# A change to a kernel

A Trainium2 kernel in Tile. Each change is traced through the code before it is run; then its result is given, and at the end why.

## The inputs

The reference program's inputs, by name, type and shape:

~~~text
x: float32 [8, 256, 256]
ctx_1024: float32 [8, 120, 256]
g_xattn: float32 [1]
g_ffn: float32 [1]
L0_xattn_w_q: float32 [256, 1024]
L0_xattn_w_kv: float32 [256, 2048]
L0_xattn_w_out: float32 [1024, 256]
L0_xattn_b_out: float32 [256]
L0_ffn_W1: float32 [8, 1024, 256]
L0_ffn_W2: float32 [8, 256, 1024]
L0_ffn_Wr: float32 [8, 256]
~~~

## The kernel

This version passes the check below. Lines that stand in the diff are not repeated here, as marked.

~~~python
from contextlib import ExitStack
import concourse.bass as bass
import concourse.tile as tile
from concourse import mybir
from concourse.bass import ds, ts
from concourse.masks import make_identity
from concourse._compat import with_exitstack
F32 = mybir.dt.float32
I32 = mybir.dt.int32
AF = mybir.ActivationFunctionType
ALU = mybir.AluOpType
AX = mybir.AxisListType
P = 128
B, N, D = 8, 256, 256
M = 120
HEADS, DH = 16, 64
INNER = HEADS * DH
E, DFF = 8, 1024
T = B * N
NBLK = T // P
GB = 4
GT = GB * P
NG = NBLK // GB
DC = D // P
IC = INNER // P
FC = DFF // P
# ... lines 27 to 35 stand in the diff
@with_exitstack
def tile_gated_xattn_moe(
    ctx: ExitStack,
    tc: tile.TileContext,
    x: bass.AP,
    ctxT: bass.AP,
    g_xattn: bass.AP,
    g_ffn: bass.AP,
    w_q: bass.AP,
    w_kv: bass.AP,
    w_out: bass.AP,
    b_out: bass.AP,
    w1T: bass.AP,
    w2T: bass.AP,
    wrT: bass.AP,
    out: bass.AP,
):
# ... lines 53 to 72 stand in the diff
    wkv_sb = part(6, 0, DC, 2 * INNER)
    wq_sb = part(7, 0, DC, INNER)
    wo_sb = part(7, DC * INNER, IC, D)
    ident = const.tile([P, P], F32, name="ident")
    make_identity(nc, ident)
    eps_t = const.tile([P, 1], F32, name="eps_t")
    nc.vector.memset(eps_t, LN_EPS)
    rank = const.tile([P, E], F32, name="rank")
    for e in range(E):
        nc.vector.memset(rank[:, e : e + 1], float(E - e))
    before = const.tile([P, P], F32, name="before")
    nc.gpsimd.memset(before, 1.0)
    nc.gpsimd.affine_select(
        before, before, [[1, P]], ALU.is_gt, 0.0, base=0, channel_multiplier=-1
    )
    ones = const.tile([P, P], F32, name="ones")
    nc.gpsimd.memset(ones, 1.0)
    tally = const.tile([P, NBLK + 1, E], F32, name="tally")
    nc.vector.memset(tally[:, 0, :], 0.0)
    first_row = const.tile([P, E], F32, name="first_row")
    for e in range(E):
        nc.vector.memset(first_row[:, e : e + 1], float(e * T))
    number = const.tile([P, NBLK], I32, name="number")
    nc.gpsimd.iota(number, [[P, NBLK]], base=0, channel_multiplier=1)
    empty = const.tile([P, XW], F32, name="empty")
    nc.vector.memset(empty, 0.0)
    nc.gpsimd.iota(empty[:, XID : XID + 1].bitcast(I32), [[0, 1]], base=T, channel_multiplier=1)
    wr_sb = const.tile([P, DC, E], F32, name="wr_sb")
    tg = const.tile([P, 2], F32, name="tg")
    bias_sb = const.tile([P, D], F32, name="bias_sb")
    def layer_norm(xb, rows, tag):
        st = small.tile([P, 2, nc.vector.BN_STATS_DIM], F32, tag="st", name=f"st_{tag}")
        mv = small.tile([P, 2, nc.vector.BN_AGGR_DIM], F32, tag="mv", name=f"mv_{tag}")
        for i in range(2):
# ... lines 107 to 114 stand in the diff
                ALU.subtract, ALU.mult,
            )
    def turned(dst, rows, tag):
        tr = ps_tr.tile([P, DC, 2, P], F32, tag="tr", name=f"lnT_{tag}")
        for i in range(2):
            for c in range(DC):
# ... lines 121 to 127 stand in the diff
            for c in range(DC):
                nc.tensor.matmul(
                    lg[:, i, :],
                    lhsT=xn2T[:, c, ts(i, P)],
                    rhs=wr_sb[:, c, :],
                    start=(c == 0),
                    stop=(c == DC - 1),
                )
        def t3(tag):
            return small.tile([P, GB, E], F32, tag=tag, name=f"{tag}_{g}")
        def t2(tag):
            return small.tile([P, GB], F32, tag=tag, name=f"{tag}_{g}")
        def wide(t):
            return t.unsqueeze(2).to_broadcast([P, GB, E])
        rank3 = rank.unsqueeze(1).to_broadcast([P, GB, E])
        def pick(p, which):
            m = t2(f"m{which}")
            nc.vector.tensor_reduce(m, p, AX.X, ALU.max)
            sc = t3(f"sc{which}")
            nc.vector.tensor_tensor(sc, p, wide(m), ALU.is_equal)
            nc.vector.tensor_tensor(sc, sc, rank3, ALU.mult)
            s = t2(f"s{which}")
            nc.vector.tensor_reduce(s, sc, AX.X, ALU.max)
            oh = t3(f"oh{which}")
            nc.vector.tensor_tensor(oh, sc, wide(s), ALU.is_equal)
            return m, oh
        lmax = t2("lmax")
        nc.vector.tensor_reduce(lmax, lg, AX.X, ALU.max)
        p = t3("p")
        nc.vector.tensor_tensor(p, lg, wide(lmax), ALU.subtract)
        nc.scalar.activation(p, p, AF.Exp)
        m1, oh1 = pick(p, 1)
        p2 = t3("p2")
        nc.vector.tensor_scalar(p2, oh1, -2.0, None, ALU.mult)
        nc.vector.tensor_tensor(p2, p2, p, ALU.add)
        m2, oh2 = pick(p2, 2)
        both = t3("both")
        nc.vector.tensor_tensor(both, oh1, oh2, ALU.add)
        for i in range(GB):
            n = g * GB + i
            nc.vector.tensor_tensor(
# ... lines 169 to 175 stand in the diff
        def t2(tag):
            return small.tile([P, GB], F32, tag=tag, name=f"{tag}_{g}")
        def wide(t):
            return t.unsqueeze(2).to_broadcast([P, GB, E])
        pp = ps_mm.tile([P, 512], F32, tag="mm", name=f"pp_{g}")
        nc.tensor.matmul(
            pp[:, : GB * E],
            lhsT=before,
            rhs=both.rearrange("p n e -> p (n e)"),
            start=True,
            stop=False,
        )
        nc.tensor.matmul(
            pp[:, : GB * E],
            lhsT=ones,
            rhs=tally[:, ts(g, GB), :].rearrange("p n e -> p (n e)"),
            start=False,
            stop=True,
        )
        den = t2("den")
        nc.vector.tensor_tensor(den, m1, m2, ALU.add)
        rden = t2("rden")
        nc.vector.reciprocal(rden, den)
        nc.vector.tensor_scalar(rden, rden, tg[:, 1:2], None, ALU.mult)
        nc.vector.tensor_tensor(both, both, p, ALU.mult)
        nc.vector.tensor_tensor(rows[:, :, D : D + E], both, wide(rden), ALU.mult)
        nc.vector.tensor_copy(
            rows[:, :, XID : XID + 1].bitcast(I32), number[:, ts(g, GB)].unsqueeze(2)
        )
        place = t3("place")
# ... lines 206 to 212 stand in the diff
            nc.vector.tensor_tensor(oh, oh, place, ALU.mult)
            slot = small.tile([P, GB], I32, tag=f"slot{which}", name=f"slot{which}_{g}")
            with nc.allow_low_precision("row numbers under 2**24, exact"):
                nc.vector.tensor_reduce(slot, oh, AX.X, ALU.add)
            for i in range(GB):
                send = nc.gpsimd.indirect_dma_start(
                    out=routed[:, :],
                    out_offset=bass.IndirectOffsetOnAxis(ap=slot[:, i : i + 1], axis=0),
                    in_=rows[:, i, :],
                    in_offset=None,
                )
                for other in sends:
# ... lines 225 to 496 stand in the diff
            allow_small_or_imprecise_dtypes=True,
        )
        nc.vector.tensor_scalar(at, at, upto[:, E - 1 : E], None, ALU.add)
        past = small.tile([P, FULLS, E], F32, tag="past", name="past", bufs=1)
        skipped = small.tile([P, FULLS, E], F32, tag="skipped", name="skipped", bufs=1)
        shape = [P, FULLS, E]
        nc.vector.tensor_tensor(
            past,
            upto.unsqueeze(1).to_broadcast(shape),
            at.unsqueeze(2).to_broadcast(shape),
            ALU.is_le,
        )
        nc.vector.tensor_tensor(
            skipped, past, full.unsqueeze(1).to_broadcast(shape), ALU.mult
        )
        expert = row("expert", FULLS)
        nc.vector.tensor_reduce(expert, past, AX.X, ALU.add)
        expert_i = row("expert_i", FULLS, I32)
        nc.vector.tensor_copy(expert_i, expert)
        before_it = row("before_it", FULLS)
        nc.vector.tensor_reduce(before_it, skipped, AX.X, ALU.add)
        nc.vector.tensor_tensor(before_it, at, before_it, ALU.subtract)
        nc.vector.tensor_scalar(before_it, before_it, float(P), None, ALU.mult)
        nc.vector.scalar_tensor_tensor(
            expert, expert, float(T), before_it, ALU.mult, ALU.add
# ... lines 522 to 643 stand in the diff
    import concourse.tile as _tile
    from concourse import mybir as _mybir
    from concourse.bass_utils import run_bass_kernel_spmd as _run
    a = {name: _np.asarray(v) for name, v in inputs.items()}
    laid_out = {
        "x": a["x"].reshape(T, D),
        "ctxT": a["ctx_1024"].reshape(B * M, D).transpose(1, 0),
        "g_xattn": a["g_xattn"],
        "g_ffn": a["g_ffn"],
        "w_q": a["L0_xattn_w_q"],
        "w_kv": a["L0_xattn_w_kv"],
        "w_out": a["L0_xattn_w_out"],
        "b_out": a["L0_xattn_b_out"],
        "w1T": a["L0_ffn_W1"].transpose(0, 2, 1),
        "w2T": a["L0_ffn_W2"].transpose(0, 2, 1),
        "wrT": a["L0_ffn_Wr"].transpose(1, 0),
    }
    nc = _bacc.Bacc("TRN2", target_bir_lowering=False, num_devices=1)
    arrays, args = {}, []
    for name, v in laid_out.items():
        v = _np.ascontiguousarray(v)
        arrays[f"in_{name}_dram"] = v
        args.append(
            nc.dram_tensor(
                f"in_{name}_dram", v.shape, _mybir.dt.from_np(v.dtype), kind="ExternalInput"
            ).ap()
        )
    args.append(
        nc.dram_tensor(
            "out_0_dram", (T, D), _mybir.dt.from_np(_np.dtype("float32")), kind="ExternalOutput"
        ).ap()
    )
    with _tile.TileContext(nc) as tc:
        tile_gated_xattn_moe(tc, *args)
    r = _run(nc, [arrays], core_ids=[0])
    return r.results[0]["out_0_dram"].reshape(B, N, D)
~~~

## The check

Each version is built for the chip and then run in the instruction-level simulator with its race detector on. The run must end, and the outputs must be finite and agree with the reference within bounds. A version can fail by a data race, a semaphore race, a deadlock, NaN or inf, wrong values, a read of memory that it has not written, or a refusal by the build. The simulator fills memory that was never written with NaN and refuses most reads of bytes that still belong to an earlier tile. Tile gives a tile its slot at its first write; tiles of one tag take their slots in the order in which the code first writes them, while other ready work may be reordered; a deadlock over slots is found when the kernel is built.

## Change 1, to the kernel above

~~~diff
--- before.py
+++ after.py
@@ -27,9 +27,9 @@
 XW = 272
 XID = D + E
 SLAB = 2 * D * DFF // P
-LASTS = E
-FULLS = 2 * NBLK - 1
-SURE = FULLS - (E - 1)
+FULLS = 29
+SURE = 16
+SPARE = 9
 NOWHERE = E * T
 LN_EPS = 1e-5
 QK_SCALE = DH**-0.5
@@ -53,20 +53,25 @@
     nc = tc.nc
     const = ctx.enter_context(tc.tile_pool(name="const", bufs=1))
     small = ctx.enter_context(tc.tile_pool(name="small", bufs=2))
-    ps_big = ctx.enter_context(
-        tc.tile_pool(name="ps_big", bufs=2, space=bass.MemoryType.PSUM)
-    )
+    late = ctx.enter_context(tc.tile_pool(name="late", bufs=1))
+    fp = ctx.enter_context(tc.tile_pool(name="ffn", bufs=2))
     ps_tr = ctx.enter_context(
         tc.tile_pool(name="ps_tr", bufs=2, space=bass.MemoryType.PSUM)
     )
-    ps_mm = ctx.enter_context(
-        tc.tile_pool(name="ps_mm", bufs=2, space=bass.MemoryType.PSUM)
+    attention = ExitStack()
+    ap = attention.enter_context(tc.tile_pool(name="attn", bufs=2))
+    ps_big = attention.enter_context(
+        tc.tile_pool(name="ps_big", bufs=1, space=bass.MemoryType.PSUM)
+    )
+    ps_mm = attention.enter_context(
+        tc.tile_pool(name="ps_mm", bufs=4, space=bass.MemoryType.PSUM)
     )
     routed = tc.dram_tile([E * T + P, XW], F32, name="routed")
     acc = tc.dram_tile([T + P, D], F32, name="acc")
     w_sb = const.tile([P, E, SLAB], F32, name="w_sb")
     def part(e, off, a, b):
         return w_sb[:, e, ds(off, a * b)].rearrange("p (a b) -> p a b", b=b)
+    oT_sb = [part(3, i * IC * N, IC, N) for i in range(2)]
     v_sb = [w_sb[:M, 4, ts(i, INNER)] for i in range(2)]
     pT_sb = part(4, 2 * INNER, 8, N)[:M]
     qT_sb = [part(5, i * IC * N, IC, N) for i in range(2)]
@@ -107,8 +112,8 @@
             nc.vector.bn_stats(st[:, i, :], xb[:, i, :])
             nc.vector.bn_aggr(mv[:, i, :], st[:, i, :])
         rstd = small.tile([P, 2], F32, tag="rstd", name=f"rstd_{tag}")
-        nc.scalar.activation(rstd, mv[:, :, 1], AF.Ln, bias=eps_t)
-        nc.scalar.activation(rstd, rstd, AF.Exp, scale=-0.5)
+        nc.scalar.activation(rstd, mv[:, :, 1], AF.Sqrt, bias=eps_t)
+        nc.vector.reciprocal(rstd, rstd)
         for i in range(2):
             nc.vector.tensor_scalar(
                 rows[i], xb[:, i, :], mv[:, i, 0:1], rstd[:, i : i + 1],
@@ -121,7 +126,8 @@
                 nc.tensor.transpose(tr[:, c, i, :], rows[i][:, ts(c, P)], ident)
         nc.vector.tensor_copy(dst, tr.rearrange("p c n t -> p c (n t)"))
     sends = []
-    def router(g, xn2T):
+    firsts = []
+    def router(g, xn2T, ps_mm):
         pl = ps_mm.tile([P, 512], F32, tag="mm", name=f"pl_{g}")
         lg = pl[:, : GB * E].rearrange("p (n e) -> p n e", e=E)
         for i in range(GB):
@@ -169,7 +175,21 @@
                 tally[:, n + 1, :], tally[:, n, :], both[:, i, :], ALU.add
             )
         return oh1, oh2, both, p, m1, m2
-    def places(g, rows, picked):
+    base = const.tile([P, E], F32, name="base")
+    def count(n, pool):
+        pc = pool.tile([P, 512], F32, tag="mm", name=f"pc_{n}")
+        nc.tensor.matmul(
+            pc[:, :E], lhsT=ones, rhs=tally[:, n, :], start=True, stop=True
+        )
+        return pc[:, :E]
+    bump = const.tile([P, E], F32, name="bump")
+    def fill_firsts():
+        nc.vector.tensor_scalar(
+            bump, count((NG - 1) * GB, ps_mm), -1.0, float(P), ALU.mult, ALU.add
+        )
+        nc.vector.tensor_scalar(bump, bump, 0.0, None, ALU.max)
+        nc.vector.tensor_tensor(base, bump, first_row, ALU.add)
+    def places(g, rows, picked, ps_mm):
         oh1, oh2, both, p, m1, m2 = picked
         def t3(tag):
             return small.tile([P, GB, E], F32, tag=tag, name=f"{tag}_{g}")
@@ -206,7 +226,7 @@
         nc.vector.tensor_tensor(
             place,
             pp[:, : GB * E].rearrange("p (n e) -> p n e", e=E),
-            first_row.unsqueeze(1).to_broadcast([P, GB, E]),
+            (first_row if g < NG - 1 else base).unsqueeze(1).to_broadcast([P, GB, E]),
             ALU.add,
         )
         for which, oh in enumerate((oh1, oh2)):
@@ -225,272 +245,282 @@
                     tc.declare_no_dep(
                         send.ins, other.ins, reason="each row of a list is sent once"
                     )
+                for first in firsts:
+                    tc.declare_no_dep(
+                        send.ins, first.ins, reason="rows behind those of the first tiles"
+                    )
                 sends.append(send)
-    with tc.tile_pool(name="attn", bufs=2) as ap:
-        ctxT_sb = ap.tile([P, DC, B * M], F32, name="ctxT_sb", bufs=1)
-        x_v = x.rearrange("(n p) d -> p n d", p=P)
-        acc_v = acc[:T, :].rearrange("(n p) d -> p n d", p=P)
-        ctx_v = ctxT.rearrange("(c p) t -> p c t", p=P)
-        wkv_v = w_kv.rearrange("(c p) f -> p c f", p=P)
-        wq_v = w_q.rearrange("(c p) f -> p c f", p=P)
-        HI = INNER // 2
-        def load_x(b):
-            xb = ap.tile([P, 2, D], F32, tag="x", name=f"x_{b}", bufs=4)
-            nc.sync.dma_start(xb, x_v[:, ts(b, 2), :])
-            return xb
-        def load_expert(e):
-            nc.sync.dma_start(
-                part(e, 0, DC, DFF), w1T[e].rearrange("(c p) f -> p c f", p=P)
-            )
-            nc.sync.dma_start(
-                part(e, DC * DFF, FC, D), w2T[e].rearrange("(c p) d -> p c d", p=P)
-            )
-        for i, src in enumerate((g_xattn, g_ffn)):
-            nc.gpsimd.dma_start(tg[:, i : i + 1], src.partition_broadcast(P))
-        nc.gpsimd.dma_start(bias_sb, b_out.partition_broadcast(P))
-        nc.gpsimd.dma_start(wr_sb, wrT.rearrange("(c p) e -> p c e", p=P))
-        xs = {}
-        nc.sync.dma_start(ctxT_sb[:, :, : 2 * M], ctx_v[:, :, : 2 * M])
-        xs[0] = load_x(0)
-        nc.scalar.dma_start(wkv_sb[:, :, :HI], wkv_v[:, :, :HI])
-        for h in range(2):
-            nc.sync.dma_start(wq_sb[:, :, ts(h, HI)], wq_v[:, :, ts(h, HI)])
-        for h in range(1, 4):
-            nc.scalar.dma_start(wkv_sb[:, :, ts(h, HI)], wkv_v[:, :, ts(h, HI)])
-        nc.sync.dma_start(ctxT_sb[:, :, 2 * M :], ctx_v[:, :, 2 * M :])
-        for b in range(1, 4):
-            xs[b] = load_x(b)
-        nc.sync.dma_start(wo_sb, w_out.rearrange("(c p) d -> p c d", p=P))
-        for e in range(E):
-            nc.sync.dma_start(
-                routed[ts(e, T), :].rearrange("(n p) w -> p n w", p=P),
-                empty.unsqueeze(1).to_broadcast([P, NBLK, XW]),
-            )
-        nc.sync.dma_start(routed[ds(NOWHERE, P), :], empty)
-        nc.sync.dma_start(acc[ds(T, P), :], empty[:, :D])
-        for e in range(4):
-            load_expert(e)
-        nc.scalar.activation(tg, tg, AF.Tanh)
-        nc.vector.tensor_scalar(bias_sb, bias_sb, tg[:, 0:1], None, ALU.mult)
-        def norm_x(b):
-            xn = [
-                ap.tile([P, D], F32, tag="xn", name=f"xn_{b}_{i}", bufs=2) for i in range(2)
-            ]
-            layer_norm(xs[b], xn, f"a{b}")
-            nc.gpsimd.tensor_tensor(
-                xs[b], xs[b], bias_sb.unsqueeze(1).to_broadcast([P, 2, D]), ALU.add
-            )
-            return xn
-        kTs = {}
-        def project_k(b, h):
-            if h == 0:
-                kTs[b] = ap.tile([P, IC, M], F32, tag="kT", name=f"kT_{b}")
-            pk = ps_mm.tile([P, 512], F32, tag="mm", name=f"pk_{b}_{h}")
-            for i in range(4):
-                for c in range(DC):
-                    nc.tensor.matmul(
-                        pk[:, ts(i, M)],
-                        lhsT=wkv_sb[:, c, ts(4 * h + i, P)],
-                        rhs=ctxT_sb[:, c, ts(b, M)],
-                        start=(c == 0),
-                        stop=(c == DC - 1),
-                    )
-            nc.vector.tensor_copy(
-                kTs[b][:, ts(h, 4), :].rearrange("p c m -> p (c m)"), pk[:, : 4 * M]
-            )
-        def project_q(b, xnT, h):
-            pq = ps_mm.tile([P, 2, N], F32, tag="mm", name=f"pq_{b}_{h}")
-            for i in range(2):
-                for c in range(DC):
-                    nc.tensor.matmul(
-                        pq[:, i, :],
-                        lhsT=wq_sb[:, c, ts(2 * h + i, P)],
-                        rhs=xnT[:, c, :],
-                        start=(c == 0),
-                        stop=(c == DC - 1),
-                    )
-            nc.scalar.copy(qT_sb[b % 2][:, ts(h, 2), :], pq)
-        def project_v(b, j):
-            pv = ps_mm.tile([P, 512], F32, tag="mm", name=f"pv_{b}_{j}")
+    ctxT_sb = ap.tile([P, DC, B * M], F32, name="ctxT_sb", bufs=1)
+    x_v = x.rearrange("(n p) d -> p n d", p=P)
+    acc_v = acc[:T, :].rearrange("(n p) d -> p n d", p=P)
+    ctx_v = ctxT.rearrange("(c p) t -> p c t", p=P)
+    wkv_v = w_kv.rearrange("(c p) f -> p c f", p=P)
+    wq_v = w_q.rearrange("(c p) f -> p c f", p=P)
+    HI = INNER // 2
+    def load_x(b):
+        xb = late.tile([P, 2, D], F32, tag="x", name=f"x_{b}", bufs=4)
+        nc.sync.dma_start(xb, x_v[:, ts(b, 2), :])
+        return xb
+    def load_expert(e):
+        nc.sync.dma_start(
+            part(e, 0, DC, DFF), w1T[e].rearrange("(c p) f -> p c f", p=P)
+        )
+        nc.sync.dma_start(
+            part(e, DC * DFF, FC, D), w2T[e].rearrange("(c p) d -> p c d", p=P)
+        )
+    for i, src in enumerate((g_xattn, g_ffn)):
+        nc.gpsimd.dma_start(tg[:, i : i + 1], src.partition_broadcast(P))
+    nc.gpsimd.dma_start(bias_sb, b_out.partition_broadcast(P))
+    nc.gpsimd.dma_start(wr_sb, wrT.rearrange("(c p) e -> p c e", p=P))
+    xs = {}
+    nc.sync.dma_start(ctxT_sb[:, :, : 2 * M], ctx_v[:, :, : 2 * M])
+    xs[0] = load_x(0)
+    nc.scalar.dma_start(wkv_sb[:, :, :HI], wkv_v[:, :, :HI])
+    for h in range(2):
+        nc.sync.dma_start(wq_sb[:, :, ts(h, HI)], wq_v[:, :, ts(h, HI)])
+    for h in range(1, 4):
+        nc.scalar.dma_start(wkv_sb[:, :, ts(h, HI)], wkv_v[:, :, ts(h, HI)])
+    nc.sync.dma_start(ctxT_sb[:, :, 2 * M :], ctx_v[:, :, 2 * M :])
+    for b in range(1, 4):
+        xs[b] = load_x(b)
+    nc.sync.dma_start(wo_sb, w_out.rearrange("(c p) d -> p c d", p=P))
+    for e in range(E):
+        nc.sync.dma_start(
+            routed[ts(e, T), :].rearrange("(n p) w -> p n w", p=P),
+            empty.unsqueeze(1).to_broadcast([P, NBLK, XW]),
+        )
+    nc.sync.dma_start(routed[ds(NOWHERE, P), :], empty)
+    nc.sync.dma_start(acc[ds(T, P), :], empty[:, :D])
+    for e in range(3):
+        load_expert(e)
+    nc.scalar.activation(tg, tg, AF.Tanh)
+    nc.vector.tensor_scalar(bias_sb, bias_sb, tg[:, 0:1], None, ALU.mult)
+    def norm_x(b):
+        xn = [
+            ap.tile([P, D], F32, tag="xn", name=f"xn_{b}_{i}", bufs=2) for i in range(2)
+        ]
+        layer_norm(xs[b], xn, f"a{b}")
+        nc.gpsimd.tensor_tensor(
+            xs[b], xs[b], bias_sb.unsqueeze(1).to_broadcast([P, 2, D]), ALU.add
+        )
+        return xn
+    kTs = {}
+    def project_k(b, h):
+        if h == 0:
+            kTs[b] = ap.tile([P, IC, M], F32, tag="kT", name=f"kT_{b}")
+        pk = ps_mm.tile([P, 512], F32, tag="mm", name=f"pk_{b}_{h}")
+        for i in range(4):
             for c in range(DC):
                 nc.tensor.matmul(
-                    pv[:M, :],
-                    lhsT=ctxT_sb[:, c, ts(b, M)],
-                    rhs=wkv_sb[:, c, ds(INNER + j * 512, 512)],
+                    pk[:, ts(i, M)],
+                    lhsT=wkv_sb[:, c, ts(4 * h + i, P)],
+                    rhs=ctxT_sb[:, c, ts(b, M)],
                     start=(c == 0),
                     stop=(c == DC - 1),
                 )
-            nc.scalar.copy(v_sb[b % 2][:, ts(j, 512)], pv[:M, :])
-        def scores(u):
-            b, o, nb = u
-            qT, kT = qT_sb[b % 2], kTs[b]
-            psc = ps_big.tile([P, 2, 512], F32, tag="big", name=f"psc_{b}_{o}_{nb}")
+        nc.vector.tensor_copy(
+            kTs[b][:, ts(h, 4), :].rearrange("p c m -> p (c m)"), pk[:, : 4 * M]
+        )
+    def project_q(b, xnT, h):
+        pq = ps_mm.tile([P, 2, N], F32, tag="mm", name=f"pq_{b}_{h}")
+        for i in range(2):
+            for c in range(DC):
+                nc.tensor.matmul(
+                    pq[:, i, :],
+                    lhsT=wq_sb[:, c, ts(2 * h + i, P)],
+                    rhs=xnT[:, c, :],
+                    start=(c == 0),
+                    stop=(c == DC - 1),
+                )
+        nc.scalar.copy(qT_sb[b % 2][:, ts(h, 2), :], pq)
+    def project_v(b, j):
+        pv = ps_mm.tile([P, 512], F32, tag="mm", name=f"pv_{b}_{j}")
+        for c in range(DC):
+            nc.tensor.matmul(
+                pv[:M, :],
+                lhsT=ctxT_sb[:, c, ts(b, M)],
+                rhs=wkv_sb[:, c, ds(INNER + j * 512, 512)],
+                start=(c == 0),
+                stop=(c == DC - 1),
+            )
+        nc.scalar.copy(v_sb[b % 2][:, ts(j, 512)], pv[:M, :])
+    def scores(u):
+        b, o, nb = u
+        qT, kT = qT_sb[b % 2], kTs[b]
+        psc = ps_big.tile([P, 2, 512], F32, tag="big", name=f"psc_{b}_{o}_{nb}")
+        for i in range(4):
+            for j in range(2):
+                nc.tensor.matmul(
+                    psc[:, j, ts(i, M)],
+                    lhsT=qT[ts(j, DH), 4 * o + i, ts(nb, P)],
+                    rhs=kT[ts(j, DH), 4 * o + i, :],
+                    start=True,
+                    stop=True,
+                )
+        mx = small.tile([P, 8], F32, tag="mx", name=f"mx_{b}_{o}_{nb}")
+        nc.vector.tensor_reduce(
+            mx.rearrange("p (j i) -> p j i", i=4),
+            psc[:, :, : 4 * M].rearrange("p j (i m) -> p j i m", m=M),
+            AX.X,
+            ALU.max,
+        )
+        nc.vector.tensor_scalar(mx, mx, -QK_SCALE, None, ALU.mult)
+        pr = ap.tile([P, 8, M], F32, tag="pr", name=f"pr_{b}_{o}_{nb}", bufs=3)
+        sm = small.tile([P, 8], F32, tag="sm", name=f"sm_{b}_{o}_{nb}")
+        for j in range(2):
             for i in range(4):
+                h = 4 * j + i
+                nc.scalar.activation(
+                    pr[:, h, :], psc[:, j, ts(i, M)], AF.Exp,
+                    bias=mx[:, h : h + 1], scale=QK_SCALE,
+                    accum_out=sm[:, h : h + 1],
+                )
+        nc.vector.reciprocal(sm, sm)
+        nc.vector.tensor_tensor(
+            pr, pr, sm.unsqueeze(2).to_broadcast([P, 8, M]), ALU.mult
+        )
+        return pr
+    def turn_pr(u, pr):
+        b, o, nb = u
+        for j in range(2):
+            tr = ps_tr.tile([P, 4, P], F32, tag="tr", name=f"tr_{b}_{o}_{nb}_{j}")
+            for i in range(4):
+                nc.tensor.transpose(tr[:M, i, :], pr[:, 4 * j + i, :], ident)
+            nc.scalar.copy(pT_sb[:, ts(j, 4), ts(nb, P)], tr[:M, :, :])
+    def weigh(b, o, ps_mm):
+        for h in range(2):
+            po = ps_mm.tile([P, 2, N], F32, tag="mm", name=f"po_{b}_{o}_{h}")
+            for k in range(2):
+                i = 2 * h + k
                 for j in range(2):
                     nc.tensor.matmul(
-                        psc[:, j, ts(i, M)],
-                        lhsT=qT[ts(j, DH), 4 * o + i, ts(nb, P)],
-                        rhs=kT[ts(j, DH), 4 * o + i, :],
+                        po[ts(j, DH), k, :],
+                        lhsT=v_sb[b % 2][:, ts(2 * (4 * o + i) + j, DH)],
+                        rhs=pT_sb[:, 4 * j + i, :],
                         start=True,
                         stop=True,
                     )
-            mx = small.tile([P, 8], F32, tag="mx", name=f"mx_{b}_{o}_{nb}")
-            nc.vector.tensor_reduce(
-                mx.rearrange("p (j i) -> p j i", i=4),
-                psc[:, :, : 4 * M].rearrange("p j (i m) -> p j i m", m=M),
-                AX.X,
-                ALU.max,
-            )
-            nc.vector.tensor_scalar(mx, mx, -QK_SCALE, None, ALU.mult)
-            pr = ap.tile([P, 8, M], F32, tag="pr", name=f"pr_{b}_{o}_{nb}", bufs=3)
-            sm = small.tile([P, 8], F32, tag="sm", name=f"sm_{b}_{o}_{nb}")
-            for j in range(2):
-                for i in range(4):
-                    h = 4 * j + i
-                    nc.scalar.activation(
-                        pr[:, h, :], psc[:, j, ts(i, M)], AF.Exp,
-                        bias=mx[:, h : h + 1], scale=QK_SCALE,
-                        accum_out=sm[:, h : h + 1],
-                    )
-            nc.vector.reciprocal(sm, sm)
-            nc.vector.tensor_tensor(
-                pr, pr, sm.unsqueeze(2).to_broadcast([P, 8, M]), ALU.mult
-            )
-            return pr
-        oTs = {}
-        def values(u, pr):
-            b, o, nb = u
-            for j in range(2):
-                tr = ps_tr.tile([P, 4, P], F32, tag="tr", name=f"tr_{b}_{o}_{nb}_{j}")
-                for i in range(4):
-                    nc.tensor.transpose(tr[:M, i, :], pr[:, 4 * j + i, :], ident)
-                nc.scalar.copy(pT_sb[:, ts(j, 4), ts(nb, P)], tr[:M, :, :])
-            if nb == 0:
-                return
-            if o == 0:
-                oTs[b] = ap.tile([P, IC, N], F32, tag="oT", name=f"oT_{b}", bufs=1)
-            for h in range(2):
-                po = ps_mm.tile([P, 2, N], F32, tag="mm", name=f"po_{b}_{o}_{h}")
-                for k in range(2):
-                    i = 2 * h + k
-                    for j in range(2):
-                        nc.tensor.matmul(
-                            po[ts(j, DH), k, :],
-                            lhsT=v_sb[b % 2][:, ts(2 * (4 * o + i) + j, DH)],
-                            rhs=pT_sb[:, 4 * j + i, :],
-                            start=True,
-                            stop=True,
-                        )
-                nc.vector.tensor_copy(oTs[b][:, ds(4 * o + 2 * h, 2), :], po)
-        groups = {}
-        def wide_out(b, k):
-            pw = ps_mm.tile([P, 512], F32, tag="mm", name=f"pw_{b}_{k}")
-            for ci in range(IC):
-                nc.tensor.matmul(
-                    pw[:, :D],
-                    lhsT=oTs[b][:, ci, ts(k, P)],
-                    rhs=wo_sb[:, ci, :],
-                    start=(ci == 0),
-                    stop=(ci == IC - 1),
-                )
-            nc.vector.scalar_tensor_tensor(
-                xs[b][:, k, :], pw[:, :D], tg[:, 0:1], xs[b][:, k, :], ALU.mult, ALU.add
-            )
-        def norm_y(b):
-            g, i = b // 2, b % 2
-            nc.sync.dma_start(acc_v[:, ts(b, 2), :], xs[b])
-            if i == 0:
-                rows = ap.tile([P, GB, XW], F32, tag="rows", name=f"rows_{g}", bufs=1)
-                nc.gpsimd.memset(rows[:, :, XID + 1 :], 0.0)
-                xn2T = ap.tile([P, DC, GT], F32, tag="xn2T", name=f"xn2T_{g}", bufs=1)
-                groups[g] = rows, xn2T
-            rows, _ = groups[g]
-            layer_norm(xs[b], [rows[:, 2 * i + k, :D] for k in range(2)], f"f{b}")
-        def turn_y(b):
-            g, i = b // 2, b % 2
-            rows, xn2T = groups[g]
-            turned(xn2T[:, :, ts(i, N)], [rows[:, 2 * i + k, :D] for k in range(2)], f"f{b}")
-        units = [(b, o, nb) for b in range(B) for o in range(2) for nb in range(2)]
-        picked = {}
-        with tc.manual_schedule(engines={mybir.EngineType.PE}):
-            xns = norm_x(0)
-            for h in range(2):
-                project_k(0, h)
-            xnT = ap.tile([P, DC, N], F32, tag="xnT", name="xnT_0")
-            turned(xnT, xns, "a0")
-            for h in range(4):
-                project_q(0, xnT, h)
-            prs = {0: scores(units[0])}
-            for j in range(2):
-                project_v(0, j)
-            xns = norm_x(1)
-            for s, (b, o, nb) in enumerate(units):
-                k = 2 * o + nb
-                if s + 1 < len(units):
-                    prs[s + 1] = scores(units[s + 1])
-                n = b + 1
-                if n < B:
-                    if k == 0:
-                        xnT = ap.tile([P, DC, N], F32, tag="xnT", name=f"xnT_{n}")
-                        turned(xnT, xns, f"a{n}")
-                        project_q(n, xnT, 0)
-                        project_k(n, 0)
-                    elif k == 1:
-                        project_q(n, xnT, 1)
-                    elif k == 2:
-                        project_q(n, xnT, 2)
-                        project_k(n, 1)
-                        project_v(n, 0)
-                    else:
-                        project_q(n, xnT, 3)
-                        project_v(n, 1)
-                if b > 0:
-                    if k < 2:
-                        wide_out(b - 1, k)
-                    if k == 1:
-                        norm_y(b - 1)
-                    if k == 3:
-                        turn_y(b - 1)
-                if k == 0 and b > 1 and b % 2 == 1:
-                    g = b // 2 - 1
-                    picked[g] = router(g, groups[g][1])
-                if k == 1 and b > 1 and b % 2 == 1:
-                    g = b // 2 - 1
-                    places(g, groups[g][0], picked[g])
-                if k == 2 and b + 2 < B:
-                    if b + 2 >= 4:
-                        xs[b + 2] = load_x(b + 2)
-                    xns = norm_x(b + 2)
-                values((b, o, nb), prs.pop(s))
-            for k in range(2):
-                wide_out(B - 1, k)
-            norm_y(B - 1)
-            turn_y(B - 1)
-            g = NG - 1
-            picked[g] = router(g, groups[g][1])
-            places(g, groups[g][0], picked[g])
-        for e in (6, 4, 5, 7):
-            load_expert(e)
-    with tc.tile_pool(name="ffn", bufs=2, reuse_waits="tile") as fp:
-        def row(tag, n, dtype=F32):
-            return small.tile([P, n], dtype, tag=tag, name=tag, bufs=1)
-        pc = ps_mm.tile([P, 512], F32, tag="mm", name="pc")
-        nc.tensor.matmul(
-            pc[:, :E], lhsT=ones, rhs=tally[:, NBLK, :], start=True, stop=True
-        )
+            nc.vector.tensor_copy(oT_sb[b % 2][:, ds(4 * o + 2 * h, 2), :], po)
+    groups = {}
+    def wide_out(b, k, ps_mm):
+        pw = ps_mm.tile([P, 512], F32, tag="mm", name=f"pw_{b}_{k}")
+        for ci in range(IC):
+            nc.tensor.matmul(
+                pw[:, :D],
+                lhsT=oT_sb[b % 2][:, ci, ts(k, P)],
+                rhs=wo_sb[:, ci, :],
+                start=(ci == 0),
+                stop=(ci == IC - 1),
+            )
+        nc.vector.scalar_tensor_tensor(
+            xs[b][:, k, :], pw[:, :D], tg[:, 0:1], xs[b][:, k, :], ALU.mult, ALU.add
+        )
+    def norm_y(b):
+        g, i = b // 2, b % 2
+        nc.sync.dma_start(acc_v[:, ts(b, 2), :], xs[b])
+        if i == 0:
+            rows = late.tile([P, GB, XW], F32, tag="rows", name=f"rows_{g}")
+            nc.gpsimd.memset(rows[:, :, XID + 1 :], 0.0)
+            xn2T = late.tile([P, DC, GT], F32, tag="xn2T", name=f"xn2T_{g}")
+            groups[g] = rows, xn2T
+        rows, _ = groups[g]
+        layer_norm(xs[b], [rows[:, 2 * i + k, :D] for k in range(2)], f"f{b}")
+    def turn_y(b):
+        g, i = b // 2, b % 2
+        rows, xn2T = groups[g]
+        turned(xn2T[:, :, ts(i, N)], [rows[:, 2 * i + k, :D] for k in range(2)], f"f{b}")
+    units = [(b, o, nb) for b in range(B) for o in range(2) for nb in range(2)]
+    picked = {}
+    manual = ctx.enter_context(tc.manual_schedule(engines={mybir.EngineType.PE}))
+    xns = norm_x(0)
+    for h in range(2):
+        project_k(0, h)
+    xnTs = {}
+    def turn_x(b):
+        xnTs[b] = ap.tile([P, DC, N], F32, tag="xnT", name=f"xnT_{b}")
+        turned(xnTs[b], xns, f"a{b}")
+    turn_x(0)
+    for h in range(2):
+        project_q(0, xnTs[0], h)
+    prs = {0: scores(units[0])}
+    for h in range(2, 4):
+        project_q(0, xnTs[0], h)
+    for j in range(2):
+        project_v(0, j)
+    xns = norm_x(1)
+    turn_x(1)
+    for s, (b, o, nb) in enumerate(units):
+        k = 2 * o + nb
+        n = b + 1
+        g = b // 2 - 1
+        routing = b > 1 and b % 2 == 1
+        if s + 1 < len(units):
+            prs[s + 1] = scores(units[s + 1])
+        if k == 0 and b > 0:
+            weigh(b - 1, 1, ps_mm)
+        if k == 2:
+            weigh(b, 0, ps_mm)
+        if k == 0 and routing:
+            picked[g] = router(g, groups[g][1], ps_mm)
+        if n < B:
+            project_q(n, xnTs[n], k)
+            if k == 0:
+                project_k(n, 0)
+            elif k == 1:
+                project_v(n, 0)
+            elif k == 3:
+                project_k(n, 1)
+                project_v(n, 1)
+        if k == 3 and n == B - 1:
+            load_expert(6)
+        if b > 0:
+            if k == 1 or k == 2:
+                wide_out(b - 1, k - 1, ps_mm)
+            if k == 2:
+                norm_y(b - 1)
+            if k == 3:
+                turn_y(b - 1)
+        if k == 1 and routing:
+            places(g, groups[g][0], picked[g], ps_mm)
+            if g == NG - 2:
+                fill_firsts()
+        if k == 2 and b + 2 < B:
+            if b + 2 >= 4:
+                xs[b + 2] = load_x(b + 2)
+            xns = norm_x(b + 2)
+        if k == 3 and b + 2 < B:
+            turn_x(b + 2)
+        turn_pr((b, o, nb), prs.pop(s))
+    attention.close()
+    fw = ctx.enter_context(tc.tile_pool(name="fw", bufs=2, reuse_waits="tile"))
+    ps_ph = ctx.enter_context(
+        tc.tile_pool(name="ps_ph", bufs=2, space=bass.MemoryType.PSUM, reuse_waits="tile")
+    )
+    ps_py = ctx.enter_context(
+        tc.tile_pool(name="ps_py", bufs=2, space=bass.MemoryType.PSUM, reuse_waits="tile")
+    )
+    def row(tag, n, dtype=F32):
+        return small.tile([P, n], dtype, tag=tag, name=tag, bufs=1)
+    def table():
         tiles_i = row("tiles_i", E, I32)
-        nc.vector.tensor_scalar(tiles_i, pc[:, :E], float(P - 1), None, ALU.add)
+        nc.vector.scalar_tensor_tensor(
+            tiles_i, count(NBLK, ps_py), -1.0, bump, ALU.add, ALU.add
+        )
         nc.vector.tensor_scalar(tiles_i, tiles_i, 7, None, ALU.arith_shift_right)
         full = row("full", E)
         nc.vector.tensor_scalar(full, tiles_i, -1.0, 0.0, ALU.add, ALU.max)
+        behind = row("behind", E)
+        nc.vector.tensor_scalar(behind, first_row, float(P), None, ALU.add)
         last_row = row("last_row", E, I32)
         nc.vector.scalar_tensor_tensor(
-            last_row, full, float(P), first_row, ALU.mult, ALU.add
+            last_row, full, float(P), behind, ALU.mult, ALU.add
         )
         upto = row("upto", E)
         one8 = row("one8", E)
         nc.vector.memset(one8, 1.0)
         nc.vector.tensor_tensor_scan(upto, one8, full, 0.0, ALU.mult, ALU.add)
+        total_i = row("total_i", 1, I32)
+        nc.vector.tensor_copy(total_i, upto[:, E - 1 : E])
         at = row("at", FULLS)
         nc.gpsimd.iota(
             at, [[1, FULLS]], base=-FULLS, channel_multiplier=0,
@@ -522,122 +552,172 @@
         )
         used = row("used", FULLS)
         nc.vector.tensor_scalar(used, at, 0.0, None, ALU.is_ge)
-        nc.vector.tensor_scalar(expert, expert, float(-NOWHERE), None, ALU.add)
+        nc.vector.tensor_scalar(expert, expert, float(P - NOWHERE), None, ALU.add)
         nc.vector.tensor_tensor(expert, expert, used, ALU.mult)
         full_row = row("full_row", FULLS, I32)
         nc.vector.tensor_scalar(full_row, expert, float(NOWHERE), None, ALU.add)
-        def load(i):
-            xt = fp.tile([P, XW], F32, tag="xt", name=f"xt_{i}", bufs=6)
-            if i < LASTS:
-                start = nc.sync.value_load(
-                    last_row[0:1, i : i + 1], min_val=0, max_val=NOWHERE - P
+        return last_row, expert_i, full_row, total_i
+    tables = []
+    spare = None
+    def take(pool, shape, tag, name, **kw):
+        if spare is None:
+            return pool.tile(shape, F32, tag=tag, name=name, **kw)
+        if tag not in spare:
+            spare[tag] = pool.tile(shape, F32, tag=tag, name=name, **kw)
+        return spare[tag]
+    def load(t):
+        kind, i = t
+        xt = take(fp, [P, XW], "xt", f"xt_{kind}{i}", bufs=6)
+        if kind == "first":
+            firsts.append(nc.sync.dma_start(xt, routed[ds(i * T, P), :]))
+            return xt
+        last_row, _, full_row, _ = tables[0]
+        if kind == "last":
+            start = nc.sync.value_load(
+                last_row[0:1, i : i + 1], min_val=0, max_val=NOWHERE - P
+            )
+        else:
+            start = nc.sync.value_load(
+                full_row[0:1, i : i + 1], min_val=0, max_val=NOWHERE
+            )
+        nc.sync.dma_start(xt, routed[ds(start, P), :])
+        return xt
+    def weights(t, xt):
+        kind, i = t
+        if kind != "full":
+            return (
+                part(i, 0, DC, DFF),
+                part(i, DC * DFF, FC, D),
+                xt[:, D + i : D + i + 1],
+            )
+        expert_i = tables[0][1]
+        e = nc.vector.value_load(expert_i[0:1, i : i + 1], min_val=0, max_val=E - 1)
+        w1 = take(fw, [P, DC, DFF], "w1", f"w1_{i}")
+        nc.vector.tensor_copy(
+            w1.rearrange("p c f -> p (c f)"),
+            w_sb[:, ds(e, 1), : DC * DFF].rearrange("p e f -> p (e f)"),
+        )
+        w2 = take(fw, [P, FC, D], "w2", f"w2_{i}")
+        nc.vector.tensor_copy(
+            w2.rearrange("p c d -> p (c d)"),
+            w_sb[:, ds(e, 1), DC * DFF :].rearrange("p e f -> p (e f)"),
+        )
+        gate = take(fp, [P, 1], "gate", f"gate_{i}", bufs=4)
+        nc.vector.tensor_copy(gate, xt[:, D : D + E][:, ds(e, 1)])
+        return w1, w2, gate
+    def turn(t, xt):
+        tr = take(ps_tr, [P, DC, P], "tr", f"xtT_{t[0]}{t[1]}")
+        for c in range(DC):
+            nc.tensor.transpose(tr[:, c, :], xt[:, ts(c, P)], ident)
+        xT = take(fp, [P, DC, P], "xT", f"xT_{t[0]}{t[1]}", bufs=3)
+        nc.vector.tensor_copy(xT, tr)
+        return xT
+    def up(t, xT, w1):
+        ph = take(ps_ph, [P, FC, P], "ph", f"ph_{t[0]}{t[1]}")
+        for f in range(FC):
+            for c in range(DC):
+                nc.tensor.matmul(
+                    ph[:, f, :],
+                    lhsT=w1[:, c, ts(f, P)],
+                    rhs=xT[:, c, :],
+                    start=(c == 0),
+                    stop=(c == DC - 1),
                 )
-            else:
-                j = i - LASTS
-                start = nc.sync.value_load(
-                    full_row[0:1, j : j + 1], min_val=0, max_val=NOWHERE
-                )
-            nc.sync.dma_start(xt, routed[ds(start, P), :])
-            return xt
-        def weights(i, xt):
-            if i < LASTS:
-                return (
-                    part(i, 0, DC, DFF),
-                    part(i, DC * DFF, FC, D),
-                    xt[:, D + i : D + i + 1],
-                )
-            j = i - LASTS
-            e = nc.vector.value_load(expert_i[0:1, j : j + 1], min_val=0, max_val=E - 1)
-            w1 = fp.tile([P, DC, DFF], F32, tag="w1", name=f"w1_{i}")
-            nc.vector.tensor_copy(
-                w1.rearrange("p c f -> p (c f)"),
-                w_sb[:, ds(e, 1), : DC * DFF].rearrange("p e f -> p (e f)"),
-            )
-            w2 = fp.tile([P, FC, D], F32, tag="w2", name=f"w2_{i}")
-            nc.vector.tensor_copy(
-                w2.rearrange("p c d -> p (c d)"),
-                w_sb[:, ds(e, 1), DC * DFF :].rearrange("p e f -> p (e f)"),
-            )
-            gate = fp.tile([P, 1], F32, tag="gate", name=f"gate_{i}", bufs=4)
-            nc.vector.tensor_copy(gate, xt[:, D : D + E][:, ds(e, 1)])
-            return w1, w2, gate
-        def turn(i, xt):
-            tr = ps_tr.tile([P, DC, P], F32, tag="tr", name=f"xtT_{i}")
-            for c in range(DC):
-                nc.tensor.transpose(tr[:, c, :], xt[:, ts(c, P)], ident)
-            xT = fp.tile([P, DC, P], F32, tag="xT", name=f"xT_{i}", bufs=3)
-            nc.vector.tensor_copy(xT, tr)
-            return xT
-        def up(i, xT, w1):
-            ph = ps_big.tile([P, FC, P], F32, tag="big", name=f"ph_{i}")
-            for f in range(FC):
-                for c in range(DC):
-                    nc.tensor.matmul(
-                        ph[:, f, :],
-                        lhsT=w1[:, c, ts(f, P)],
-                        rhs=xT[:, c, :],
-                        start=(c == 0),
-                        stop=(c == DC - 1),
-                    )
-            hT = fp.tile([P, FC, P], F32, tag="hT", name=f"hT_{i}")
-            nc.scalar.activation(hT, ph, AF.Silu)
-            return hT
-        last_add = []
-        def down(i, hT, w2, gate, xt):
-            py = ps_mm.tile([P, 512], F32, tag="mm", name=f"py_{i}")
-            for f in range(FC):
-                nc.tensor.matmul(
-                    py[:, :D],
-                    lhsT=hT[:, f, :],
-                    rhs=w2[:, f, :],
-                    start=(f == 0),
-                    stop=(f == FC - 1),
-                )
-            y = fp.tile([P, D], F32, tag="y", name=f"y_{i}", bufs=3)
-            nc.vector.tensor_scalar(y, py[:, :D], gate, None, ALU.mult)
-            sure = i >= N_TILES - SURE
-            add = nc.gpsimd.indirect_dma_start(
-                out=out[:, :] if sure else acc[:, :],
-                out_offset=bass.IndirectOffsetOnAxis(
-                    ap=xt[:, XID : XID + 1].bitcast(I32), axis=0
+        hT = take(fp, [P, FC, P], "hT", f"hT_{t[0]}{t[1]}")
+        nc.scalar.activation(hT, ph, AF.Silu)
+        return hT
+    last_add = []
+    def down(t, hT, w2, gate, xt):
+        py = take(ps_py, [P, 512], "mm", f"py_{t[0]}{t[1]}")
+        for f in range(FC):
+            nc.tensor.matmul(
+                py[:, :D],
+                lhsT=hT[:, f, :],
+                rhs=w2[:, f, :],
+                start=(f == 0),
+                stop=(f == FC - 1),
+            )
+        y = take(fp, [P, D], "y", f"y_{t[0]}{t[1]}", bufs=3)
+        nc.vector.tensor_scalar(y, py[:, :D], gate, None, ALU.mult)
+        sure = t[0] == "full" and t[1] >= FULLS - SURE
+        add = nc.gpsimd.indirect_dma_start(
+            out=out[:, :] if sure else acc[:, :],
+            out_offset=bass.IndirectOffsetOnAxis(
+                ap=xt[:, XID : XID + 1].bitcast(I32), axis=0
+            ),
+            in_=y,
+            in_offset=None,
+            compute_op=ALU.add,
+        )
+        if last_add:
+            tc.add_manual_dep(
+                add.ins,
+                last_add[-1].ins.name,
+                mybir.DependencyInfo(
+                    mybir.DependencyClass.Sync, mybir.DependencyReason.DATA
                 ),
-                in_=y,
-                in_offset=None,
-                compute_op=ALU.add,
-            )
-            if last_add:
-                tc.add_manual_dep(
-                    add.ins,
-                    last_add[-1].ins.name,
-                    mybir.DependencyInfo(
-                        mybir.DependencyClass.Sync, mybir.DependencyReason.DATA
-                    ),
-                    reason="sums of one token",
-                )
-            last_add.append(add)
-            if i == N_TILES - SURE - 1:
-                move = nc.sync.dma_start(out, acc[:T, :])
-                last_add.append(move)
-        N_TILES = LASTS + FULLS
-        AHEAD = 4
-        xts = {i: load(i) for i in range(AHEAD)}
-        ready, pending = {}, None
-        with tc.manual_schedule(engines={mybir.EngineType.PE}):
-            for i in range(N_TILES):
-                if i == 0:
-                    ready[0] = (turn(0, xts[0]), weights(0, xts[0]))
-                if i + AHEAD < N_TILES:
-                    xts[i + AHEAD] = load(i + AHEAD)
-                xT, (w1, w2, gate) = ready.pop(i)
-                if i + 1 < N_TILES:
-                    nxt = xts[i + 1]
-                    w = weights(i + 1, nxt)
-                    ready[i + 1] = (turn(i + 1, nxt), w)
-                hT = up(i, xT, w1)
-                if pending is not None:
-                    down(*pending)
-                pending = (i, hT, w2, gate, xts.pop(i))
-            down(*pending)
+                reason="sums of one token",
+            )
+        last_add.append(add)
+        if t == ("full", FULLS - SURE - 1):
+            move = nc.sync.dma_start(out, acc[:T, :])
+            last_add.append(move)
+    state = {"ready": None, "pending": None}
+    def open_tile(t, xt):
+        state["ready"] = (t, xt, weights(t, xt), turn(t, xt))
+    def close_tile():
+        if state["pending"] is not None:
+            down(*state["pending"])
+            state["pending"] = None
+    def go_up():
+        t, xt, (w1, w2, gate), xT = state["ready"]
+        hT = up(t, xT, w1)
+        return t, hT, w2, gate, xt
+    order = [("first", e) for e in (0, 1, 2, 6, 3, 4, 5, 7)]
+    order += [("last", e) for e in range(E)]
+    order += [("full", j) for j in range(SPARE, FULLS)]
+    AHEAD = 4
+    xts = {i: load(order[i]) for i in range(AHEAD)}
+    load_expert(5)
+    open_tile(order[0], xts[0])
+    g = NG - 1
+    for i, t in enumerate(order):
+        if i == 16:
+            total_i = tables[0][3]
+            total = nc.values_load(total_i[0:1, 0:1], min_val=0, max_val=FULLS)
+            with tc.If(total > FULLS - SPARE):
+                spare = {}
+                for j in range(SPARE):
+                    tj = ("full", j)
+                    xt = load(tj)
+                    w1, w2, gate = weights(tj, xt)
+                    hT = up(tj, turn(tj, xt), w1)
+                    down(tj, hT, w2, gate, xt)
+                spare = None
+        new = go_up()
+        if i + AHEAD < len(order):
+            if i + AHEAD == 8:
+                tables.append(table())
+            xts[i + AHEAD] = load(order[i + AHEAD])
+        if i + 1 < len(order):
+            open_tile(order[i + 1], xts[i + 1])
+        if i == 0:
+            weigh(B - 1, 1, ps_py)
+            load_expert(4)
+        close_tile()
+        state["pending"] = new
+        if i == 1:
+            for k in range(2):
+                wide_out(B - 1, k, ps_py)
+            norm_y(B - 1)
+            load_expert(3)
+            load_expert(7)
+        if i == 2:
+            turn_y(B - 1)
+            picked[g] = router(g, groups[g][1], ps_py)
+        if i == 3:
+            places(g, groups[g][0], picked[g], ps_py)
+    close_tile()
 def kernel(**inputs):
     import numpy as _np
     import concourse.bacc as _bacc
~~~

### Trace

**Step 1. Hunks in order.**
- Constants: `FULLS = 29`, `SURE = 16`, new `SPARE = 9`; `LASTS` is gone.
- Pools: new `late`, `fp` now opened at the top, `attention` ExitStack; `ps_big` bufs 1, `ps_mm` bufs 4; `oT_sb` moves into slab 3.
- Layer norm: Ln and Exp become Sqrt and a reciprocal.
- Routing: `firsts`, `base`, `bump`, `count`, `fill_firsts`; `router` and `places` take a pool; group 3 uses `base`; a second `declare_no_dep`.
- Attention: dedented; `weigh` split from `turn_pr`; projections re-timed; expert loads moved; the last router runs inside the expert loop.
- Expert phase: pools `fw`, `ps_ph`, `ps_py`; tiles "first", "last", "full"; nine spare tiles under `tc.If`.

**Step 2. PSUM.** Attention: `ps_tr` has 2 slots of 2*2*128*4 = 2048 B (2 banks), `ps_big` one slot of 4096 B (2 banks), `ps_mm` 4 banks, making 8. Later: `ps_tr` 2, `ps_ph` 2 x 4096 B (4 banks), `ps_py` 2, again 8. `attention.close()` closes ps_mm, ps_big and attn, the top of the pool stack, before the new pools open. It fits exactly.

**Step 3. SBUF in bytes per partition.** w_sb 8*4096*4 = 131072. Other const, padded to 32: 1536 (ident, before, ones) + 544 tally + 1088 empty + 1024 bias + 64 wr + 64 number + 192 (eps, rank, first_row, tg, base, bump) = 4512.

late: 8192 + 4352 + 4096 = 16640. fp: xt 6528, gate 128, xT 3072, hT 8192, y 3072 = 20992. attn: ctxT 7680, xn 2048, kT 7680, pr 11520, xnT 4096 = 33024; fw is 32768, so attn is the peak.

small: eight t3 tags 2048, seven t2 tags 448, slots 128, st/mv/rstd/mx/sm 384, rows 192+32+128+640, past and skipped 1856, total 5856. Sum 212096 against about 212,800 (about 208 KiB). It fits with about 700 B left, given that the Trainium skill's SBUF page puts usable space at about 208 KiB; the margin is a small risk.

**Step 4. Are q and k projected before scores reads them?** Startup: `project_q` h 0, 1 write chunks 0..3, then `scores(units[0])` reads chunks 0..3. In batch b at k=3, `scores` for (n,0,0) is issued before `project_q(n, ., 3)`; it reads chunks 0..3, written at k=0 and 1, and kT chunks from `project_k(n, 0)` at k=0. At k=1 of the next batch o=1 needs chunks 4..7, projected at k=2 and 3. Every read has its writer.

**Step 5. v, pT, oT.** `weigh(b, 0)` at k=2 follows `turn_pr` of (b,0,1) at k=1 and precedes that of (b,1,0). `weigh(b-1, 1)` at k=0 precedes `turn_pr` of (b,0,0), and precedes `project_v(n, 0)` at k=1, which overwrites the same parity. `wide_out(b-1)` at k=1 and 2 reads the other oT parity from `weigh(b, 0)`. Consistent.

**Step 6. Slabs and expert loads.** Slabs 0..2 hold nothing else. Slab 6 (wkv) is loaded at b=6, k=3 after `project_v(7,1)`, its last reader. Slab 5 (qT) loads after all scores; slab 4 (v, pT) after `weigh(B-1,1)`; slabs 3 and 7 (oT, wq, wo) after both `wide_out`. `up` of expert 3 is at i=4, traced after its load at i=1. Tile orders these overlaps.

**Step 7. Rotations.** rows_3 is first written at b=7, k=2; `places(2)` read rows_2 at k=1. xs[4] loads at b=2, k=2, when xs[0] ended at b=1, k=2. xnT_2 at b=0, k=3 replaces xnT_0, which is finished. With one `big` slot, `scores(s+1)` waits only for vector and scalar readers of the previous one, not for later PE work. No slot cycle shows.

**Step 8. Does group 3 write rows that the first tiles read?** `fill_firsts` runs at b=7, k=1 after `router(2)` wrote tally[:,12]. bump = max(128 - c, 0). Group 3 places are at least e*T + bump + c, hence at least e*T + 128. The firsts read `routed[ds(i * T, P), :]`, rows below that. All eight firsts are traced by i=3, before `places(3)`, so every send sees them. The dropped dependencies join disjoint rows. If c < 128 the hole keeps `empty` rows: gate 0, ids T+p.

**Step 9. The table.** `table()` runs at i=4, after `router(3)` at i=2 wrote tally[:,16]. tiles_i = (count - 1 + bump) >> 7; for L=500, 499>>7 = 3, full = 2, last_row = e*T + 384, correct. At L=2048: full 14, last_row e*T+1920, maximum 16256 = NOWHERE - P. `count` is one PSUM input beside SBUF `bump`, legal. The expression `float(P - NOWHERE)` adds the first tile's 128 to each full row. Total is at least 32 - 16 = 16, so j >= 13 has at >= 0 and holds real tokens only; `SURE` holds. Two experts of 2048 give 28, under 29.

**Step 10. acc order.** `norm_y(7)` writes acc rows 1792..2047 after `down(0)`, whose ids are tokens of batches 0..5 or padding. Tokens of batches 6 and 7 appear first in last and full tiles. The move to `out` follows full 12; spares 0..8 come earlier and add to acc.

**Step 11. The conditional block.** j=8 is used when total >= 21, matching `total > FULLS - SPARE`. Slots before it: xt 15..19 hold five of six, the spare takes the sixth; w1_9 holds one of two, the spare the other; hT 15 one of two; gate and xT have room. Each spare tag takes one tile, reused for j = 0..8, and is free afterwards for xt 20, w1_10 and hT 16. No slot deadlock.

Is the manual dependency of `down(15)` on an add inside the block safe when the branch is skipped? Nothing printed shows how that edge is lowered. The accesses to acc carry the same order, and Tile schedules the block as a unit. It stays a residual risk.

**Step 12. Layer norm.** Sqrt(var + eps) then vector `reciprocal` gives rstd; the ScalarE page recommends this pair's engines, and its measured sqrt error (58 ULP) is small.

**Step 13. Weighing.** No certain fault emerged. Remaining risks are the SBUF margin of about 700 B and the dependency crossing the If. The riskiest new access is the firsts' unordered read beside group 3's sends; `nc.vector.tensor_tensor(base, bump, first_row, ALU.add)` closes it by keeping the rows apart. The version is expected to pass.

Verdict before the run: it passes the check (chance of passing: 69 in 100).

### Result

The version passed the check.

## Why change 1 passed

A near version deadlocked:

~~~text
DeadlockException: Deadlock detected!
Tile xt_full0_3607 (needed by I-3606, BassTileConditionalBlock from kernel.py::681) is waiting for a slot of tag 'xt' of pool 'ffn' (bufs=6); only 5 of that tag's slots are held (by xt_full10_3449, xt_full11_3498, xt_full12_3547, xt_full9_3400, xt_last7_3351), but this control-flow block can't start until as many are free as its body uses.
If the tiles on a line above must be live at the same time, raise bufs= for their tag or give some of them another tag.
  line 747, in kernel: with _tile.TileContext(nc) as tc:
~~~

From that version to this one:

~~~diff
--- before.py
+++ after.py
@@ -559,7 +559,14 @@
         return last_row, expert_i, full_row, total_i
     tables = []
+    spare = None
+    def take(pool, shape, tag, name, **kw):
+        if spare is None:
+            return pool.tile(shape, F32, tag=tag, name=name, **kw)
+        if tag not in spare:
+            spare[tag] = pool.tile(shape, F32, tag=tag, name=name, **kw)
+        return spare[tag]
     def load(t):
         kind, i = t
-        xt = fp.tile([P, XW], F32, tag="xt", name=f"xt_{kind}{i}", bufs=6)
+        xt = take(fp, [P, XW], "xt", f"xt_{kind}{i}", bufs=6)
         if kind == "first":
             firsts.append(nc.sync.dma_start(xt, routed[ds(i * T, P), :]))
@@ -586,26 +593,26 @@
         expert_i = tables[0][1]
         e = nc.vector.value_load(expert_i[0:1, i : i + 1], min_val=0, max_val=E - 1)
-        w1 = fw.tile([P, DC, DFF], F32, tag="w1", name=f"w1_{i}")
+        w1 = take(fw, [P, DC, DFF], "w1", f"w1_{i}")
         nc.vector.tensor_copy(
             w1.rearrange("p c f -> p (c f)"),
             w_sb[:, ds(e, 1), : DC * DFF].rearrange("p e f -> p (e f)"),
         )
-        w2 = fw.tile([P, FC, D], F32, tag="w2", name=f"w2_{i}")
+        w2 = take(fw, [P, FC, D], "w2", f"w2_{i}")
         nc.vector.tensor_copy(
             w2.rearrange("p c d -> p (c d)"),
             w_sb[:, ds(e, 1), DC * DFF :].rearrange("p e f -> p (e f)"),
         )
-        gate = fp.tile([P, 1], F32, tag="gate", name=f"gate_{i}", bufs=4)
+        gate = take(fp, [P, 1], "gate", f"gate_{i}", bufs=4)
         nc.vector.tensor_copy(gate, xt[:, D : D + E][:, ds(e, 1)])
         return w1, w2, gate
     def turn(t, xt):
-        tr = ps_tr.tile([P, DC, P], F32, tag="tr", name=f"xtT_{t[0]}{t[1]}")
+        tr = take(ps_tr, [P, DC, P], "tr", f"xtT_{t[0]}{t[1]}")
         for c in range(DC):
             nc.tensor.transpose(tr[:, c, :], xt[:, ts(c, P)], ident)
-        xT = fp.tile([P, DC, P], F32, tag="xT", name=f"xT_{t[0]}{t[1]}", bufs=3)
+        xT = take(fp, [P, DC, P], "xT", f"xT_{t[0]}{t[1]}", bufs=3)
         nc.vector.tensor_copy(xT, tr)
         return xT
     def up(t, xT, w1):
-        ph = ps_ph.tile([P, FC, P], F32, tag="ph", name=f"ph_{t[0]}{t[1]}")
+        ph = take(ps_ph, [P, FC, P], "ph", f"ph_{t[0]}{t[1]}")
         for f in range(FC):
             for c in range(DC):
@@ -617,10 +624,10 @@
                     stop=(c == DC - 1),
                 )
-        hT = fp.tile([P, FC, P], F32, tag="hT", name=f"hT_{t[0]}{t[1]}")
+        hT = take(fp, [P, FC, P], "hT", f"hT_{t[0]}{t[1]}")
         nc.scalar.activation(hT, ph, AF.Silu)
         return hT
     last_add = []
     def down(t, hT, w2, gate, xt):
-        py = ps_py.tile([P, 512], F32, tag="mm", name=f"py_{t[0]}{t[1]}")
+        py = take(ps_py, [P, 512], "mm", f"py_{t[0]}{t[1]}")
         for f in range(FC):
             nc.tensor.matmul(
@@ -631,5 +638,5 @@
                 stop=(f == FC - 1),
             )
-        y = fp.tile([P, D], F32, tag="y", name=f"y_{t[0]}{t[1]}", bufs=3)
+        y = take(fp, [P, D], "y", f"y_{t[0]}{t[1]}", bufs=3)
         nc.vector.tensor_scalar(y, py[:, :D], gate, None, ALU.mult)
         sure = t[0] == "full" and t[1] >= FULLS - SURE
@@ -680,4 +687,5 @@
             total = nc.values_load(total_i[0:1, 0:1], min_val=0, max_val=FULLS)
             with tc.If(total > FULLS - SPARE):
+                spare = {}
                 for j in range(SPARE):
                     tj = ("full", j)
@@ -686,4 +694,5 @@
                     hT = up(tj, turn(tj, xt), w1)
                     down(tj, hT, w2, gate, xt)
+                spare = None
         new = go_up()
         if i + AHEAD < len(order):
~~~

The near version broke at the `tc.If` block of nine spare tiles. It is traced at i=16. By then `xt` tiles of orders 15 to 19 (last7, full9 to full12) are live: `AHEAD = 4`, and last7 is still pending. That is five of `bufs=6`, so one slot is free.

The message of the near version lists exactly these five holders. It states the deciding rule: the block cannot start until as many slots of a tag are free as its body uses. There each of the nine trips called `fp.tile(...)` for a fresh `xt_full…`. One free slot was too few, and the holders' last readers are traced after the block. The exact number the builder asked for is not printed.

In this version `spare = {}` makes `take` call `pool.tile` once per tag and return `spare[tag]` on later trips, so the body uses one `xt` slot, and one is free. The other tags also fit: w1_9 and w2_9 hold one of two each, hT of order 15 one of two. `spare = None` restores fresh tiles afterwards. The nine trips reuse the same tiles, so they are ordered by the tile dependencies.

Not run: whether `w1` or `hT` would have stopped the near version had `xt` not.

On a chip. No chip run of this version is shown, and a pass in the simulator leaves that open.

The trace in hindsight. Step 11 decided it: "xt 15..19 hold five of six, the spare takes the sixth" matches the five holders in the message, and "Each spare tag takes one tile" names what the near version lacked. Recounted: step 3 sums to 212096 B, about 700 B under about 212,800; step 8's bound e*T + 128; step 9's maximum 16256; step 10's order of the move.

Step 11 left open how the dependency across a skipped branch is lowered; the pass settles it for the branch the test data took, and the check does not print which. The margin doubt of step 3 is settled, since the build accepted it. The closing step put the riskiest access at the firsts' reads, while the near version broke at the block's slots.

To carry over. When a loop of tiles is moved into a Tile conditional block, count for each tag the slots live across the block's start and those its body uses; for a tag with slots held across the start, the body's new tiles must fit in what is left, which one reused tile per tag achieves here.
